# A change to a kernel

A Trainium2 kernel in raw Bass for eight cores. Each change is traced through the code before it is run; then its result is given, and at the end why.

## The inputs

From the reference program:

~~~python
kernel_name = 'mk_conv_preact_d2_conv_nchw128_67c502'
_drawn_inputs = setup_inputs
def setup_inputs(seed: int = 0):
    np.random.seed(seed)
    _w = jnp.asarray
    def _rec_inputs():
        import jax
        import jax.numpy as jnp
        _gk = jax.random.key(seed)
        x = -0.000125 + 0.9999 * jax.random.normal(jax.random.fold_in(_gk, 1), (16, 128, 128, 128), jnp.float32)
        return x
    x = _rec_inputs()
    def _L0_conv_setup():
        import jax, jax.numpy as jnp
        import numpy as np
        key = jax.random.key(seed)
        k1, k2 = jax.random.split(key)
        x = jax.random.normal(k1, (16, 128, 128, 128), dtype=jnp.float32)
        weight = jax.random.normal(k2, (128, 128, 3, 3), dtype=jnp.float32)
        return {'x': x, 'weight': weight}
    _L0_conv_all = _L0_conv_setup()
    _L0_conv_in = {k: v for k, v in _L0_conv_all.items() if k in ('weight', )}
    del _L0_conv_all
    def _L1_conv_setup():
        import jax, jax.numpy as jnp
        import numpy as np
        key = jax.random.key(seed)
        k1, k2 = jax.random.split(key)
        z_e = jax.random.normal(k1, (32, 128, 64, 64), dtype=jnp.float32)
        embedding = jax.random.normal(k2, (512, 128), dtype=jnp.float32)
        return {'z_e': z_e, 'embedding': embedding}
    _L1_conv_all = _L1_conv_setup()
    _L1_conv_in = {k: v for k, v in _L1_conv_all.items() if k in ('embedding', )}
    del _L1_conv_all
    return {
        "x": x,
        "L0_conv_weight": _L0_conv_in["weight"],
        "L1_conv_embedding": _L1_conv_in["embedding"],
    }
def setup_inputs(seed=0):
    import zlib
    import numpy as np
    out = dict(_drawn_inputs(seed))
    spreads = {}
    factors = {}
    for name, (base, spread) in spreads.items():
        noise = np.random.default_rng([zlib.crc32(name.encode()), seed]).standard_normal(out[name].shape)
        drawn = base * np.exp(spread * noise) if base else spread * noise
        out[name] = jnp.asarray(drawn.astype(out[name].dtype))
    for name, factor in factors.items():
        out[name] = (out[name] * factor).astype(out[name].dtype)
    return out
~~~

## The kernel

This version passes the check below.

~~~python
from contextlib import ExitStack
import numpy as np
import concourse.bass as bass
from concourse import mybir
F32 = mybir.dt.float32
F16 = mybir.dt.float16
I32 = mybir.dt.int32
U32 = mybir.dt.uint32
ALU = mybir.AluOpType
ACT = mybir.ActivationFunctionType
AX = mybir.AxisListType
P = 128
CORES = 8
IMGS, H, W = 16 // CORES, 128, 128
CODES = 512
BLOCKS = CODES // P
TAPS = 9
SEGS = 4
KW = 3
PROW = 2
COUPLES = 2 * PROW
ROWS = 4
CH = ROWS * W
TILES = CH // P
CPI = H // ROWS
PPI = CPI // 2
PAIRS = IMGS * PPI
HALO = 2
GROUP = 4
EPS = 1e-5
SLOTS = 2 * TILES
ADDS = (6, 4)
L_VQ = PPI + 2
L_OUT = L_VQ + 1
L_BN = PPI + 1
RING = PAIRS
EARLY = PPI + 2
LOADS = 4
ACT_PAIRS = tuple(range(0, PPI - 2, 2))
BN_PAIRS = [tuple(p for p in range(PPI) if m > 0 or p not in ACT_PAIRS) for m in range(IMGS)]
ACT_SHARE = len(ACT_PAIRS) / PPI
CODE_BUFFERS = 4
PLACES = 4
SCORE_BANKS = 3
SUM_BANKS = 3
FIRST_SUM = 2 * (PAIRS + 1 - L_OUT)
ALL_TILES = PAIRS * SLOTS
ZS = 64.0
WS = 256.0
C_ID, C_GRP = 0, P
C_ALL = 2 * P
SU_EMAX = 3
SU_SCALED = 16
SU_SEGS = SU_SCALED + 3
SU_DONE = SU_SEGS + 2 * KW
CODES_SPLIT = 8 + BLOCKS + TILES
CODES_DONE = CODES_SPLIT + 3 * BLOCKS + 1
GN_DVE = 8
GN_TURN = {(1, 0): 0, (1, 1): 1, (2, 0): 2, (2, 1): 3}
GN_SLOT = {(1, 1): {"means": (PPI - 3, 0), "sums": (PPI - 3, 6), "variance": (PPI - 2, 0), "root": (PPI - 2, 1),
                    "scalars": (PPI - 2, 3)},
           (2, 0): {"sums": (L_VQ - 2, 7), "variance": (L_VQ - 1, 0), "root": (L_VQ - 1, 1),
                    "scalars": (L_VQ - 1, 2)},
           (2, 1): {"sums": (PAIRS, 5), "variance": (PAIRS, 6), "root": (PAIRS, 7), "scalars": (PAIRS + 1, 0)}}
Z_LATE = (L_VQ - 1, 3)
def gn_now(part, t, j):
    for gn, slots in GN_SLOT.items():
        if slots.get(part) == (t, j):
            return gn
    return None
def adds(p, n=0):
    return ADDS[0] * min(p, PPI) + ADDS[1] * max(p - PPI, 0) + n
def constants():
    c = np.zeros((P, C_ALL), np.float32)
    c[:, C_ID:C_ID + P] = np.eye(P)
    c[:, C_GRP:C_GRP + P] = np.kron(np.eye(P // GROUP), np.full((GROUP, GROUP), 1.0 / GROUP))
    return c
def walk(step):
    stages = (("build", -1, PAIRS - 1), ("conv", 0, PAIRS), ("end", 1, PAIRS + 1), ("zb", -1, PAIRS - 2),
              ("vq", L_VQ, PAIRS + L_VQ), ("vq_next", L_VQ - 1, PAIRS + L_VQ - 1),
              ("out", L_OUT, PAIRS + L_OUT), ("out_late", L_OUT + 1, PAIRS + L_OUT + 1))
    for t in range(-1, PAIRS + L_OUT + 1):
        step(t, {stage for stage, lo, hi in stages if lo <= t < hi})
def tile_of(t, j):
    return SLOTS * (t - L_VQ) + j
def in_parts(p, h):
    return not (p + L_VQ > PAIRS or h == 0 or p == 0)
def parts_made(c, step=1):
    return sum(in_parts(n // 2, n % 2) for n in range(c - step, -1, -step))
def program(nc, x, weight, embedding, const, out):
    ctx = ExitStack()
    with ctx:
        def sb(name, shape, dt=F32):
            return ctx.enter_context(nc.sbuf_tensor(name, shape, dt))
        def pb(name, shape, dt=F32):
            return ctx.enter_context(nc.psum_tensor(name, shape, dt))
        def sem(name):
            return ctx.enter_context(nc.semaphore(name))
        ring = sb("ring", [P, RING, COUPLES, 2, W])
        cst = sb("cst", [P, C_ALL])
        id16 = sb("id16", [P, P], F16)
        grp_px = sb("grp_px", [P, P])
        m1 = sb("m1", [P, COUPLES, W])
        wT = sb("wT", [P, 2, SEGS * KW, P], F16)
        eT = sb("eT", [P, 2, CODES], F16)
        eR = sb("eR", [P, 2, BLOCKS, P], F16)
        code_bias = sb("code_bias", [P, CODES])
        zb = [sb(f"zb{k}", [P, 2 * COUPLES + HALO, W + HALO]) for k in range(2)]
        t32 = [sb(f"t32{k}", [P, COUPLES, W + HALO]) for k in range(2)]
        th = sb("th", [P, 2, SEGS, COUPLES, W + HALO], F16)
        junk = sb("junk", [P, 2 * CH], mybir.dt.bfloat16)
        z32v = [sb(f"z32v{h}", [P, CH]) for h in range(2)]
        eT32 = sb("eT32", [P, CODES])
        zv = [sb(f"zv{h}", [P, 2, CH], F16) for h in range(2)]
        scores = [sb(f"scores{q}", [P, CODES]) for q in range(TILES)]
        best = [sb(f"best{q}", [P, 8]) for q in range(TILES)]
        place = [sb(f"place{n}", [P, TILES, 8], U32) for n in range(PLACES)]
        codes = [sb(f"codes{n}", [P, TILES, P]) for n in range(CODE_BUFFERS)]
        bn = [sb(f"bn{m}", [P, 2 * len(BN_PAIRS[m]), 6]) for m in range(IMGS)]
        mix = sb("mix", [P, 8])
        stat = [None, sb("stat1", [P, 2, PPI, 1]), sb("stat2", [P, 2, PAIRS, 1])]
        neg_shift1 = [sb(f"neg_shift1{m}", [P, 1]) for m in range(IMGS)]
        neg_shift2 = [sb(f"neg_shift2{m}", [P, 1]) for m in range(IMGS)]
        gn_ab = [None] + [[sb(f"gn_ab{k}{m}", [P, 3]) for m in range(IMGS)] for k in (1, 2)]
        gt = sb("gt", [P, 16])
        small = sb("small", [P, 16])
        conv_scale = small[:, 0:1]
        code_scale = small[:, 1:2]
        neg_conv_scale = small[:, 3:4]
        conv_unscale = sb("conv_unscale", [P, 1])[:, :]
        def scratch(slot, shape):
            n = int(np.prod(shape))
            names = "abc"[:len(shape)]
            flat = ring[:, slot:slot + 2].rearrange("p s c e w -> p (s c e w)")[:, 0:n]
            return flat.rearrange(f"p ({' '.join(names)}) -> p {' '.join(names)}",
                                  **{k: v for k, v in zip(names[1:], shape[1:])})
        S0 = EARLY
        w_nat = scratch(S0, [P, TAPS])
        w_mid = scratch(S0 + 2, [KW, P])
        w_sum = scratch(S0 + 6, [KW, P])
        w_seg = scratch(S0 + 4, [SEGS * KW, P])
        e_nat = sb("e_nat", [P, BLOCKS, P])[:, :, :]
        e_sc = sb("e_sc", [P, BLOCKS, P])[:, :, :]
        diag = sb("diag", [P, BLOCKS, P])[:, :, :]
        ones = sb("ones", [P, P])[:, :]
        ps_m = [pb(f"ps_m{s}", [P, CH]) for s in range(SEGS)]
        ps_score = [pb(f"ps_score{k}", [P, CODES]) for k in range(SCORE_BANKS)]
        ps_code = pb("ps_code", [P, CH])
        ps_t16 = [ps[:, 0:P // 2].bitcast(F16) for ps in ps_score[1:3]]
        loaded = [sem(f"loaded{n}") for n in range(LOADS)]
        bn_done = sem("bn_done")
        mix_done = sem("mix_done")
        gathered = [sem(f"gathered{n}") for n in range(CODE_BUFFERS)]
        stored = [sem(f"stored{h}") for h in range(2)]
        stat_done = [None, sem("stat1_done"), sem("stat2_done")]
        zb_done = sem("zb_done")
        t32_done = sem("t32_done")
        thi_done = sem("thi_done")
        th_done = [sem(f"th_done{s}") for s in range(SEGS)]
        seg_done = sem("seg_done")
        x1_done = sem("x1_done")
        x_kept = sem("x_kept")
        m1_done = sem("m1_done")
        sum_begun = sem("sum_begun")
        shift_done = sem("shift_done")
        shift2_done = sem("shift2_done")
        shift_pe = sem("shift_pe")
        gn_means = sem("gn_means")
        z32v_done = sem("z32v_done")
        zhv_done = sem("zhv_done")
        zv_done = [sem(f"zv_done{h}") for h in range(2)]
        score_done = sem("score_done")
        best_done = sem("best_done")
        place_done = sem("place_done")
        code_done = sem("code_done")
        out_done = sem("out_done")
        gn_dve = sem("gn_dve")
        gn_pe = sem("gn_pe")
        gn_act = sem("gn_act")
        gn_scaled = sem("gn_scaled")
        gn_ready = [None, sem("gn_ready1"), sem("gn_ready2")]
        in_const, in_w, in_e = sem("in_const"), sem("in_w"), sem("in_e")
        su_dve = sem("su_dve")
        su_pe = sem("su_pe")
        su_pool = sem("su_pool")
        codes_dve = sem("codes_dve")
        codes_pe = sem("codes_pe")
        xp = x.rearrange("b c (k r) w -> c b k (r w)", r=2 * ROWS)
        ov = out.rearrange("b c (k r) w -> c b k (r w)", r=2 * ROWS)
        def pixels(pair):
            return ring[:, pair % RING, :, :, :].rearrange("p c e w -> p (c e w)")
        def slot(pair, h):
            return pixels(pair)[:, h * CH:(h + 1) * CH]
        def rows(pair, e):
            return ring[:, pair % RING, :, e, :]
        def seg_input(p, s):
            i, j, op = ((1, 2, ALU.add), (2, 1, ALU.subtract), (0, 2, ALU.subtract), (3, 1, ALU.subtract))[s]
            d = [zb[p % 2][:, 2 * (n // 2):2 * (n // 2) + 2 * COUPLES, :].rearrange(
                "p (k e) w -> p k e w", e=2)[:, :, n % 2, :] for n in (i, j)]
            return d[0], d[1], op
        def kept_scaled(p):
            return p >= PPI
        def begun_by_pe(y):
            return y == 0
        def couples(ps):
            return ps[:, :].rearrange("p (k w) -> p k w", w=W)
        def sum_bank(y):
            return ps_m[1 + y % SUM_BANKS][:, :] if y >= FIRST_SUM else ps_code[:, :]
        def gn_bank(gn):
            return ps_m[0] if gn == (2, IMGS - 1) else ps_code
        def wait_loaded(eng, p):
            eng.wait_ge(loaded[p % LOADS], 16 * (p // LOADS + 1))
        def wait_gathered(eng, c):
            eng.wait_ge(gathered[c % CODE_BUFFERS], 16 * TILES * (c // CODE_BUFFERS + 1))
        def transform(eng, p, s):
            if s == 0:
                eng.wait_ge(zb_done, 3 * (p + 1))
            if s >= 2:
                eng.wait_ge(th_done[s - 2], p + 1)
            elif p >= 1:
                eng.wait_ge(th_done[s + 2], p)
            a, b, op = seg_input(p, s)
            eng.tensor_tensor(t32[s % 2][:, :, :], a, b, op).then_inc(t32_done, 1)
        def lo(eng, p, s):
            eng.wait_ge(thi_done, SEGS * p + s + 1)
            eng.tensor_tensor(th[:, 1, s, :, :], t32[s % 2][:, :, :], th[:, 0, s, :, :],
                              ALU.subtract).then_inc(th_done[s], 1)
        def lo_vq(eng, p, h):
            eng.wait_ge(zhv_done, parts_made(2 * p + h) + 1)
            eng.tensor_tensor(zv[h][:, 1, :], z32v[h][:, :], zv[h][:, 0, :], ALU.subtract).then_inc(zv_done[h], 1)
        def lo_vq_on_dve(p, h):
            return in_parts(p, h)
        block = ctx.enter_context(nc.Block())
        @block.sync
        def _(sp):
            sp.dma_start(cst[:, :], const).then_inc(in_const, 16)
            sp.dma_start(w_nat.rearrange("p a b -> p (a b)"),
                         weight.rearrange("o c i j -> o (c i j)")).then_inc(in_w, 16)
            sp.dma_start(e_nat, embedding.rearrange("(b k) c -> k b c", k=P)).then_inc(in_e, 16)
            def load(p):
                if p >= LOADS:
                    sp.wait_ge(loaded[p % LOADS], 16 * (p // LOADS))
                sp.dma_start(pixels(p), xp[:, p // PPI, p % PPI, :]).then_inc(loaded[p % LOADS], 16)
            def store(p):
                sp.wait_ge(out_done, 2 * (p + 1))
                if p >= 2:
                    sp.wait_ge(stored[p % 2], 16 * (p // 2))
                sp.dma_start(ov[:, p // PPI, p % PPI, :], pixels(p)).then_inc(stored[p % 2], 16)
            for p in range(EARLY):
                load(p)
            sp.wait_ge(su_dve, SU_DONE)
            for p in range(EARLY, PAIRS):
                load(p)
            for p in range(PAIRS):
                store(p)
            for n in range(2):
                sp.wait_ge(stored[n], 16 * (PAIRS // 2))
        @block.scalar
        def _(act):
            def gn_root(gn):
                act.wait_ge(gn_dve, GN_DVE * GN_TURN[gn] + 3)
                nc.scalar.activation(gt[:, 6:7], gt[:, 5:6], ACT.Sqrt, scale=-1.0).then_inc(gn_act, 1)
            def stats1(p):
                i = ACT_PAIRS.index(p)
                for n in range(2):
                    if i > 0 or n == 1:
                        act.wait_ge(stat_done[1], 2 * i + n)
                    nc.scalar.activation(junk[:, :], pixels(p), (ACT.Identity, ACT.Square)[n],
                                         bias=neg_shift1[0][:, :], accum_out=stat[1][:, n, i, :]
                                         ).then_inc(stat_done[1], 1)
            def stats2(p, n):
                act.wait_ge(x1_done, adds(p + 1))
                if n == 0 and p % PPI == 0:
                    act.wait_ge(shift2_done, p // PPI + 1)
                if p > 0 or n == 1:
                    act.wait_ge(stat_done[2], 2 * p + n)
                else:
                    act.wait_ge(stat_done[1], 2 * len(ACT_PAIRS))
                nc.scalar.activation(junk[:, :], pixels(p), (ACT.Identity, ACT.Square)[n],
                                     bias=neg_shift2[p // PPI][:, :], accum_out=stat[2][:, n, p, :],
                                     scale=conv_scale if kept_scaled(p) else 1.0
                                     ).then_inc(stat_done[2], 1)
            def scalars(k, m):
                return dict(bias=gn_ab[k][m][:, 1:2], scale=gn_ab[k][m][:, 0:1])
            def z_conv(p):
                m, first = p // PPI, p % PPI == 0
                if first:
                    act.wait_ge(gn_ready[1], m + 1)
                if p >= 1:
                    act.wait_ge(zb_done, 3 * p)
                if p >= 2:
                    act.wait_ge(t32_done, SEGS * (p - 1))
                if first:
                    last = ring[:, (p + PPI - 1) % RING, COUPLES - 1, :, :]
                    nc.scalar.activation(zb[p % 2][:, 0:HALO, HALO:], last, ACT.Identity,
                                         **scalars(1, m)).then_inc(zb_done, 1)
                else:
                    nc.scalar.copy(zb[p % 2][:, 0:HALO, :], zb[(p - 1) % 2][:, 2 * COUPLES:, :]).then_inc(zb_done, 1)
                if p > 0:
                    act.wait_ge(zb_done, 3 * p + 1)
                    nc.scalar.activation(zb[p % 2][:, HALO:, HALO:],
                                         pixels(p).rearrange("p (r w) -> p r w", w=W), ACT.Identity,
                                         **scalars(1, m)).then_inc(zb_done, 1)
                act.wait_ge(zb_done, 3 * p + 2)
                r0 = 0 if first else HALO
                nc.scalar.copy(zb[p % 2][:, r0:, 0:HALO], zb[p % 2][:, r0:, W:]).then_inc(zb_done, 1)
            def hi(p, s):
                n = SEGS * p + s
                act.wait_ge(t32_done, n + 1)
                if p >= 1:
                    act.wait_ge(seg_done, n - SEGS + 1)
                nc.scalar.copy(th[:, 0, s, :, :], t32[s % 2][:, :, :]).then_inc(thi_done, 1)
            def z_vq(p, h):
                c, m = 2 * p + h, p // PPI
                act.wait_ge(gn_ready[2], m + 1)
                act.wait_ge(gn_scaled, m + 1)
                if c >= 2 and in_parts(p - 1, h):
                    act.wait_ge(zv_done[h], parts_made(c, 2))
                elif c >= 2:
                    act.wait_ge(score_done, TILES * (c - 1))
                unit = 2 if kept_scaled(p) else 0
                nc.scalar.activation(z32v[h][:, :], slot(p, h), ACT.Identity, bias=gn_ab[2][m][:, 1:2],
                                     scale=gn_ab[2][m][:, unit:unit + 1]).then_inc(z32v_done, 1)
            def hi_vq(p, h):
                c = 2 * p + h
                if c >= 2:
                    act.wait_ge(score_done, TILES * (c - 1))
                act.wait_ge(z32v_done, c + 1)
                nc.scalar.copy(zv[h][:, 0, :], z32v[h][:, :]).then_inc(zhv_done, 1)
            def keep_x(p, e):
                act.wait_ge(x1_done, adds(p - 1, 3 + e if kept_scaled(p - 1) else 5 + e))
                nc.scalar.mul(couples(ps_m[2 + e]), rows(p, e), conv_unscale).then_inc(x_kept, 1)
            def keep_m1(p):
                act.wait_ge(seg_done, SEGS * p + 1)
                if kept_scaled(p - 1):
                    act.wait_ge(x1_done, adds(p - 1, 2))
                nc.scalar.copy(m1[:, :, :], couples(ps_m[0])).then_inc(m1_done, 1)
            def begin_sum(y):
                if y < FIRST_SUM:
                    act.wait_ge(out_done, y)
                elif y < FIRST_SUM + SUM_BANKS:
                    act.wait_ge(x1_done, adds(PAIRS))
                else:
                    act.wait_ge(out_done, y - SUM_BANKS + 1)
                nc.scalar.mul(sum_bank(y), slot(y // 2, y % 2),
                              conv_scale if kept_scaled(y // 2) else 1.0).then_inc(sum_begun, 1)
            def keep_sum(y):
                act.wait_ge(code_done, y + 1)
                nc.scalar.copy(slot(y // 2, y % 2), sum_bank(y)).then_inc(out_done, 1)
            def step(t, on):
                z_late = t == Z_LATE[0]
                if t == -1:
                    z_conv(0)
                for j in range(SLOTS):
                    if j == 1 and "out_late" in on:
                        keep_sum(2 * (t - 1 - L_OUT) + 1)
                    if j == 1 and "conv" in on and kept_scaled(t):
                        keep_x(t, 1)
                    if j == 2 and "conv" in on and kept_scaled(t):
                        keep_m1(t)
                    if j == 7 and "build" in on and kept_scaled(t + 1):
                        keep_x(t + 1, 0)
                    if j in (1, 3) and "end" in on:
                        stats2(t - 1, j // 2)
                    if j in (3, 7) and "out" in on and not begun_by_pe(2 * (t - L_OUT) + j // 4):
                        begin_sum(2 * (t - L_OUT) + j // 4)
                    if j in (2, 3, 5, 7) and "build" in on:
                        hi(t + 1, {2: 0, 3: 1, 5: 2, 7: 3}[j])
                    if j == (7 if t == -1 else 4) and "zb" in on:
                        z_conv(t + 2)
                    if gn_now("root", t, j) is not None:
                        gn_root(gn_now("root", t, j))
                    if "vq_next" in on:
                        for h in range(2):
                            if j == (Z_LATE[1] if z_late else 2 + 4 * h):
                                z_vq(t + 1 - L_VQ, h)
                                if in_parts(t + 1 - L_VQ, h):
                                    hi_vq(t + 1 - L_VQ, h)
                    if j == 5 and "out" in on:
                        keep_sum(2 * (t - L_OUT))
            act.wait_ge(in_const, 16)
            act.wait_ge(shift_pe, 1)
            nc.scalar.mul(neg_shift1[0][:, :], ps_code[:, 0:1], -1.0).then_inc(shift_done, 1)
            act.wait_ge(shift_done, 1)
            for p in ACT_PAIRS:
                wait_loaded(act, p)
                stats1(p)
            gn_root((1, 0))
            walk(step)
        @block.gpsimd
        def _(pool):
            pool.wait_ge(su_dve, SU_EMAX)
            nc.gpsimd.partition_all_reduce(small[:, 9:10], small[:, 8:9], P,
                                           bass.bass_isa.ReduceOp.max).then_inc(su_pool, 1)
            def gather(i):
                c, q = i // TILES, i % TILES
                pool.wait_ge(place_done, i + 1)
                if c >= CODE_BUFFERS and q == 0:
                    pool.wait_ge(code_done, c - CODE_BUFFERS + 1)
                nc.gpsimd.indirect_dma_start(
                    codes[c % CODE_BUFFERS][:, q, :], None, embedding,
                    bass.IndirectOffsetOnAxis(ap=place[c % PLACES][:, q, 0:1], axis=0)
                    ).then_inc(gathered[c % CODE_BUFFERS], 16)
            def step(t, on):
                z_late = t == Z_LATE[0]
                for j in range(SLOTS):
                    if 0 <= tile_of(t, j) - 2 < ALL_TILES:
                        gather(tile_of(t, j) - 2)
                    if j == 0 and "conv" in on and t < L_VQ:
                        lo(pool, t, 3)
                    if j == 1 and t == -1:
                        pool.wait_ge(t32_done, 1)
                    turns = (0, 2, 4, 6) if "vq" in on else (1, 2, 4, 6)
                    if j in turns and "build" in on and (t, j) != (-1, 1):
                        transform(pool, t + 1, turns.index(j))
            walk(step)
        @block.tensor
        def _(pe):
            def group_shift(m):
                wait_loaded(pe, m * PPI)
                if m > 0:
                    pe.wait_ge(gn_ready[1], m)
                nc.tensor.matmul(ps_code[:, 4 * m:4 * m + 1], cst[:, C_GRP:C_GRP + P], pixels(m * PPI)[:, 0:1],
                                 start=True, stop=True).then_inc(shift_pe, 1)
            pe.wait_ge(in_const, 16)
            group_shift(0)
            pe.wait_ge(su_dve, SU_SEGS)
            for n in range(KW):
                for s in range(SEGS):
                    mm = nc.tensor.transpose(ps_m[n][:, s * P:(s + 1) * P], w_seg[:, SEGS * n + s, :],
                                             cst[:, C_ID:C_ID + P])
                mm.then_inc(su_pe, 1)
            pe.wait_ge(su_dve, SU_DONE)
            def turn_codes(b):
                pe.wait_ge(codes_dve, CODES_SPLIT + 3 * b)
                if b == BLOCKS:
                    for n in range(BLOCKS):
                        mm = nc.tensor.matmul(ps_score[0][:, n * P:(n + 1) * P], ones, diag[:, n, :],
                                              start=True, stop=True)
                    mm.then_inc(codes_pe, 1)
                    return
                for part in range(2):
                    nc.tensor.transpose(ps_t16[part], eR[:, part, b, :], id16[:, :]).then_inc(codes_pe, 1)
                nc.tensor.transpose(ps_score[0][:, b * P:(b + 1) * P], e_sc[:, b, :],
                                    cst[:, C_ID:C_ID + P]).then_inc(codes_pe, 1)
            def gn_sums(gn):
                n, m = gn
                if n == 1:
                    pe.wait_ge(gn_means, GN_TURN[gn] + 1)
                    mm = nc.tensor.matmul(gn_bank(gn)[:, 0:2], cst[:, C_GRP:C_GRP + P], gt[:, 2:4],
                                          start=True, stop=True)
                else:
                    pe.wait_ge(stat_done[2], 2 * PPI * (m + 1))
                    if gn_bank(gn) is ps_m[0]:
                        pe.wait_ge(m1_done, PPI)
                    mm = nc.tensor.matmul(gn_bank(gn)[:, 0:2 * PPI].rearrange("p (n k) -> p n k", k=PPI), grp_px[:, :],
                                          stat[2][:, :, m * PPI:(m + 1) * PPI, 0], start=True, stop=True)
                mm.then_inc(gn_pe, 1)
            products = [(j, wp, 0) for j in range(KW) for wp in range(2)] + [(j, 0, 1) for j in range(KW)]
            def segment(p, s, part):
                if part == 1:
                    pe.wait_ge(th_done[s], p + 1)
                else:
                    pe.wait_ge(thi_done, SEGS * p + s + 1)
                    if s >= 2 and kept_scaled(p):
                        pe.wait_ge(x_kept, 2 * (p - PPI) + s - 1)
                    elif s == 0 and p >= 1 and kept_scaled(p - 1):
                        pe.wait_ge(m1_done, p - PPI)
                    elif p >= 1:
                        pe.wait_ge(x1_done, adds(p - 1, ((2, 4, 5, 6), (0, 2))[kept_scaled(p - 1)][s]))
                for n in (range(2 * KW), range(2 * KW, len(products)))[part]:
                    j, wp, zp = products[n]
                    mm = nc.tensor.matmul(couples(ps_m[s]), wT[:, wp, KW * s + j, :],
                                          th[:, zp, s, :, HALO - j:HALO - j + W],
                                          start=(n == 0 and not (s >= 2 and kept_scaled(p))),
                                          stop=(n == len(products) - 1),
                                          skip_group_check=(s >= 2 and kept_scaled(p)))
                if part:
                    mm.then_inc(seg_done, 1)
            def score(i):
                c, q = i // TILES, i % TILES
                if i == 0:
                    pe.wait_ge(codes_dve, CODES_DONE)
                if q == 0 and in_parts(c // 2, c % 2):
                    pe.wait_ge(zv_done[c % 2], parts_made(c, 2) + 1)
                elif q == 0:
                    pe.wait_ge(z32v_done, c + 1)
                if i >= SCORE_BANKS:
                    pe.wait_ge(best_done, i - SCORE_BANKS + 1)
                tile = slice(q * P, (q + 1) * P)
                ps = ps_score[i % SCORE_BANKS][:, :]
                if not in_parts(c // 2, c % 2):
                    nc.tensor.matmul(ps, z32v[c % 2][:, tile], eT32[:, :], start=True, stop=True).then_inc(score_done, 1)
                    return
                z = zv[c % 2]
                nc.tensor.matmul(ps, z[:, 0, tile], eT[:, 0, :], start=True, stop=False)
                nc.tensor.matmul(ps, z[:, 0, tile], eT[:, 1, :], start=False, stop=False)
                nc.tensor.matmul(ps, z[:, 1, tile], eT[:, 0, :],
                                 start=False, stop=True).then_inc(score_done, 1)
            def begin_sum(y):
                nc.tensor.matmul(sum_bank(y), cst[:, C_ID:C_ID + P],
                                 slot(y // 2, y % 2), start=True, stop=False)
            def add_codes(y):
                if not begun_by_pe(y):
                    pe.wait_ge(sum_begun, y)
                wait_gathered(pe, y)
                for n in range(TILES):
                    mm = nc.tensor.matmul(sum_bank(y)[:, n * P:(n + 1) * P], codes[y % CODE_BUFFERS][:, n, :],
                                          cst[:, C_ID:C_ID + P], start=False, stop=(n == TILES - 1),
                                          skip_group_check=not begun_by_pe(y))
                mm.then_inc(code_done, 1)
            def step(t, on):
                for j in range(SLOTS):
                    if "conv" in on and t == L_VQ:
                        segment(t, j // 2, j % 2)
                    if "vq" in on:
                        score(tile_of(t, j))
                    if "out_late" in on and j == 1:
                        add_codes(2 * (t - 1 - L_OUT) + 1)
                    if "out" in on and j in (3, 7) and begun_by_pe(2 * (t - L_OUT) + j // 4):
                        begin_sum(2 * (t - L_OUT) + j // 4)
                    if "out" in on and j == 5:
                        add_codes(2 * (t - L_OUT))
                    if "conv" in on and t != L_VQ:
                        segment(t, j // 2, j % 2)
                    if gn_now("sums", t, j) is not None:
                        gn_sums(gn_now("sums", t, j))
                if 1 <= t <= BLOCKS + 1:
                    turn_codes(t - 1)
            def keep_busy(n):
                for _ in range(n):
                    nc.tensor.matmul(ps_m[3][:, :], wT[:, 0, 0, :], wT[:, 0, 0:TILES, :].rearrange("p a b -> p (a b)"),
                                     start=True, stop=True)
            wait_loaded(pe, PPI - 2)
            keep_busy(6)
            gn_sums((1, 0))
            keep_busy(9)
            group_shift(1)
            walk(step)
        @block.vector
        def _(dve):
            v = nc.vector
            links = [0]
            def bn_stats(p, h):
                m = p // PPI
                wait_loaded(dve, p)
                v.bn_stats(bn[m][:, 2 * BN_PAIRS[m].index(p % PPI) + h, :], slot(p, h)
                           ).then_inc(bn_done, 1)
            def bn_pair(p):
                for h in range(2):
                    bn_stats(p, h)
            def mix_sums():
                n = len(ACT_PAIRS)
                dve.wait_ge(stat_done[1], 2 * n)
                v.tensor_reduce(mix[:, 0:2], stat[1][:, :, 0:n, 0], AX.X, ALU.add).then_inc(mix_done, 1)
                dve.wait_ge(mix_done, 1)
                v.tensor_scalar(mix[:, 2:4], mix[:, 0:2], 1.0 / (H * W), None, ALU.mult).then_inc(mix_done, 1)
            def link(ins):
                links[0] += 1
                ins.then_inc(su_dve, 1)
                dve.wait_ge(su_dve, links[0])
            def scale_embedding():
                dve.wait_ge(in_const, 16)
                v.tensor_scalar(e_sc, e_nat, small[:, 7:8], None, ALU.mult).then_inc(codes_dve, 1)
                dve.wait_ge(codes_dve, 1)
                v.tensor_copy(eR[:, 0], e_sc).then_inc(codes_dve, 1)
                v.tensor_tensor(e_nat, e_sc, e_sc, ALU.mult).then_inc(codes_dve, 1)
                dve.wait_ge(codes_dve, 3)
                v.tensor_tensor(eR[:, 1], e_sc, eR[:, 0], ALU.subtract).then_inc(codes_dve, 1)
                v.tensor_reduce(small[:, 12:16], e_nat, AX.X, ALU.add).then_inc(codes_dve, 1)
                dve.wait_ge(codes_dve, 5)
                for b in range(BLOCKS):
                    v.tensor_scalar(diag[:, b, :], cst[:, C_ID:C_ID + P], small[:, 12 + b:13 + b],
                                    None, ALU.mult).then_inc(codes_dve, 1)
                v.memset(ones, 1.0).then_inc(codes_dve, 1)
                v.tensor_copy(id16[:, :], cst[:, C_ID:C_ID + P]).then_inc(codes_dve, 1)
                v.tensor_scalar(grp_px[:, :], cst[:, C_GRP:C_GRP + P], 1.0 / (H * W), None,
                                ALU.mult).then_inc(codes_dve, 1)
                for k in range(TILES):
                    v.memset(best[k][:, :], 3.0e38).then_inc(codes_dve, 1)
                dve.wait_ge(codes_dve, CODES_SPLIT)
            dve.wait_ge(in_w, 16)
            link(v.tensor_reduce(small[:, 4:5], w_nat.rearrange("p a b -> p (a b)"), AX.X, ALU.max,
                                 apply_absolute_value=True))
            dve.wait_ge(in_e, 16)
            link(v.tensor_reduce(small[:, 5:6], e_nat.rearrange("p a b -> p (a b)"), AX.X, ALU.max,
                                 apply_absolute_value=True))
            link(v.tensor_copy(small[:, 8:9], small[:, 5:6]))
            assert links[0] == SU_EMAX
            dve.wait_ge(su_pool, 1)
            link(v.tensor_copy(small[:, 5:6], small[:, 9:10]))
            link(v.tensor_scalar(small[:, 4:6], small[:, 4:6], 2.0 ** -80, 2.0 ** 80, ALU.max, ALU.min))
            link(v.tensor_scalar(small[:, 10:12].bitcast(I32), small[:, 4:6].bitcast(I32), 0x7F800000,
                                 None, ALU.bitwise_and))
            link(v.reciprocal(small[:, 6:8], small[:, 10:12]))
            link(v.tensor_scalar(small[:, 6:8], small[:, 6:8], WS, None, ALU.mult))
            link(v.tensor_scalar(conv_scale, small[:, 10:11], 1.0 / (WS * ZS), None, ALU.mult))
            link(v.tensor_scalar(neg_conv_scale, conv_scale, -1.0, None, ALU.mult))
            link(v.reciprocal(conv_unscale, conv_scale))
            link(v.tensor_scalar(code_scale, small[:, 11:12], 1.0 / WS, None, ALU.mult))
            link(v.tensor_scalar(small[:, 2:3], small[:, 11:12], -0.5 * ZS / WS, None, ALU.mult))
            taps = w_nat.rearrange("p c t -> p t c")
            f0, f1, f2 = (taps[:, KW * i:KW * i + KW, :] for i in (2, 1, 0))
            seg = [w_seg[:, KW * s:KW * s + KW, :] for s in range(SEGS)]
            v.tensor_scalar(seg[2], f0, small[:, 6:7], None, ALU.mult).then_inc(su_dve, 1)
            v.tensor_scalar(seg[3], f2, small[:, 6:7], None, ALU.mult).then_inc(su_dve, 1)
            v.tensor_scalar(w_mid, f1, small[:, 6:7], 0.5, ALU.mult, ALU.mult).then_inc(su_dve, 1)
            dve.wait_ge(su_dve, SU_SCALED)
            v.tensor_tensor(w_sum, seg[2], seg[3], ALU.add).then_inc(su_dve, 1)
            dve.wait_ge(su_dve, SU_SCALED + 1)
            v.scalar_tensor_tensor(seg[0], w_sum, 0.5, w_mid, ALU.mult, ALU.add).then_inc(su_dve, 1)
            v.scalar_tensor_tensor(seg[1], w_sum, 0.5, w_mid, ALU.mult, ALU.subtract).then_inc(su_dve, 1)
            for p in BN_PAIRS[0][:2]:
                for h in range(2):
                    bn_stats(p, h)
            for part in range(2):
                for n in range(KW):
                    turned = ps_m[n][:, :].rearrange("p (s o) -> p s o", o=P)
                    w_hi, w_lo = (wT[:, k, SEGS * n:SEGS * (n + 1), :] for k in range(2))
                    if part == 0:
                        dve.wait_ge(su_pe, n + 1)
                        v.tensor_copy(w_hi, turned).then_inc(su_dve, 1)
                    else:
                        dve.wait_ge(su_dve, SU_SEGS + n + 1)
                        v.tensor_tensor(w_lo, turned, w_hi, ALU.subtract).then_inc(su_dve, 1)
            for p in BN_PAIRS[0][2:5]:
                for h in range(2):
                    bn_stats(p, h)
            scale_embedding()
            for p in BN_PAIRS[0][5:-1]:
                for h in range(2):
                    bn_stats(p, h)
            mix_sums()
            for h in range(2):
                bn_stats(BN_PAIRS[0][-1], h)
            def keep_codes(b):
                for part in range(3 if b < BLOCKS else 1):
                    dve.wait_ge(codes_pe, 3 * b + part + 1)
                    if part == 2:
                        v.tensor_copy(eT32[:, b * P:(b + 1) * P], ps_score[0][:, b * P:(b + 1) * P]).then_inc(codes_dve, 1)
                    elif b < BLOCKS:
                        v.tensor_copy(eT[:, part, b * P:(b + 1) * P], ps_t16[part]).then_inc(codes_dve, 1)
                    else:
                        v.tensor_scalar(code_bias[:, :], ps_score[0][:, :], small[:, 2:3], None,
                                        ALU.mult).then_inc(codes_dve, 1)
            def gn_part(gn, part):
                k, m = gn
                base = GN_DVE * GN_TURN[gn]
                def col(n):
                    return gt[:, n:n + 1]
                def after(n):
                    dve.wait_ge(gn_dve, base + n)
                if part == "means":
                    dve.wait_ge(bn_done, 2 * sum(len(BN_PAIRS[n]) for n in range(m + 1)))
                    dve.wait_ge(shift_done, m + 1)
                    v.bn_aggr(mix[:, 4:6], bn[m][:, :, :]).then_inc(mix_done, 1)
                    dve.wait_ge(mix_done, 3 + 3 * m)
                    first = gt[:, 2:4] if m > 0 else mix[:, 6:8]
                    v.tensor_tensor(first[:, 0:1], mix[:, 4:5], neg_shift1[m][:, :], ALU.add).then_inc(mix_done, 1)
                    dve.wait_ge(mix_done, 4 + 3 * m)
                    square = v.scalar_tensor_tensor(first[:, 1:2], first[:, 0:1], first[:, 0:1], mix[:, 5:6],
                                                    ALU.mult, ALU.add)
                    if m > 0:
                        square.then_inc(gn_means, 1)
                    else:
                        square.then_inc(mix_done, 1)
                        dve.wait_ge(mix_done, 5)
                        v.scalar_tensor_tensor(gt[:, 2:4], mix[:, 6:8], 1.0 - ACT_SHARE, mix[:, 2:4],
                                               ALU.mult, ALU.add).then_inc(gn_means, 1)
                elif part == "variance":
                    sums = gn_bank(gn)
                    dve.wait_ge(gn_pe, GN_TURN[gn] + 1)
                    if k == 1:
                        v.tensor_copy(gt[:, 0:2], sums[:, 0:2]).then_inc(gn_dve, 1)
                    else:
                        v.tensor_reduce(gt[:, 0:2], sums[:, 0:2 * PPI].rearrange("p (n k) -> p n k", k=PPI),
                                        AX.X, ALU.add).then_inc(gn_dve, 1)
                    after(1)
                    v.scalar_tensor_tensor(col(4), col(0), col(0), col(1), ALU.mult,
                                           ALU.subtract).then_inc(gn_dve, 1)
                    after(2)
                    v.tensor_scalar(col(5), col(4), 0.0, EPS, ALU.min, ALU.subtract).then_inc(gn_dve, 1)
                    shift = neg_shift1[m] if k == 1 else neg_shift2[m]
                    v.scalar_tensor_tensor(col(10), col(0), -1.0, shift[:, :], ALU.mult,
                                           ALU.add).then_inc(gn_dve, 1)
                else:
                    if k == 1:
                        after(4)
                        v.tensor_copy(neg_shift2[m][:, :], col(10)).then_inc(shift2_done, 1)
                    dve.wait_ge(gn_act, GN_TURN[gn] + 1)
                    v.reciprocal(col(7), col(6)).then_inc(gn_dve, 1)
                    after(5)
                    v.scalar_tensor_tensor(col(8), col(7), col(5), col(7), ALU.mult, ALU.mult).then_inc(gn_dve, 1)
                    after(6)
                    v.tensor_scalar(col(9), col(8), 0.5, 1.5, ALU.mult, ALU.add).then_inc(gn_dve, 1)
                    after(7)
                    v.scalar_tensor_tensor(gn_ab[k][m][:, 0:1], col(9), ZS, col(7), ALU.mult,
                                           ALU.mult).then_inc(gn_dve, 1)
                    after(8)
                    v.tensor_tensor(gn_ab[k][m][:, 1:2], col(10), gn_ab[k][m][:, 0:1], ALU.mult
                                    ).then_inc(gn_ready[k], 1)
                    if k == 2:
                        v.tensor_scalar(gn_ab[k][m][:, 2:3], gn_ab[k][m][:, 0:1], conv_scale, None,
                                        ALU.mult).then_inc(gn_scaled, 1)
            def z_rows_0():
                dve.wait_ge(gn_ready[1], 1)
                v.tensor_scalar(zb[0][:, HALO:, HALO:], pixels(0).rearrange("p (r w) -> p r w", w=W),
                                gn_ab[1][0][:, 0:1], gn_ab[1][0][:, 1:2], ALU.mult, ALU.add).then_inc(zb_done, 1)
            def top(i):
                c, q = i // TILES, i % TILES
                dve.wait_ge(score_done, i + 1)
                if c >= 1:
                    dve.wait_ge(place_done, i - TILES + 1)
                if i == 0:
                    dve.wait_ge(codes_dve, CODES_DONE)
                v.tensor_tensor_reduce(scores[q][:, :], ps_score[i % SCORE_BANKS][:, :],
                                       code_bias[:, :], 1.0, -3.0e38, ALU.add, ALU.max,
                                       best[q][:, 0:1]).then_inc(best_done, 1)
            def find(i):
                c, q = i // TILES, i % TILES
                dve.wait_ge(best_done, i + 1)
                if q == 0 and c >= PLACES:
                    wait_gathered(dve, c - PLACES)
                v.max_index(place[c % PLACES][:, q, :], best[q][:, :],
                            scores[q][:, :]).then_inc(place_done, 1)
            def add(p, s, e, turn):
                dve.wait_ge(seg_done, SEGS * p + s + 1)
                if turn > 2:
                    dve.wait_ge(x1_done, adds(p, turn - 2))
                v.scalar_tensor_tensor(rows(p, e), couples(ps_m[s]),
                                       neg_conv_scale if e == 1 and s == 1 else conv_scale, rows(p, e),
                                       ALU.mult, ALU.add).then_inc(x1_done, 1)
            def add_middle(p, e):
                dve.wait_ge(seg_done, SEGS * p + 2)
                dve.wait_ge(m1_done, p - PPI + 1)
                dve.wait_ge(x_kept, 2 * (p - PPI) + 1 + e)
                v.tensor_tensor(rows(p, e), m1[:, :, :], couples(ps_m[1]), (ALU.add, ALU.subtract)[e]
                                ).then_inc(x1_done, 1)
            def add_edge(p, e):
                dve.wait_ge(seg_done, SEGS * p + 3 + e)
                dve.wait_ge(x1_done, adds(p, 1 + e))
                v.tensor_tensor(rows(p, e), rows(p, e), couples(ps_m[2 + e]), ALU.add).then_inc(x1_done, 1)
            def step(t, on):
                for j in range(SLOTS):
                    i = tile_of(t, j)
                    if "vq" in on:
                        top(i)
                    if 0 <= i - 1 < ALL_TILES:
                        find(i - 1)
                    if j == 0 and "end" in on:
                        add_edge(t - 1, 1) if kept_scaled(t - 1) else add(t - 1, 3, 1, 6)
                    if j == 2 and "conv" in on and not kept_scaled(t):
                        add(t, 0, 0, 1)
                        add(t, 0, 1, 2)
                    if j == 4 and "conv" in on and kept_scaled(t):
                        add_middle(t, 0)
                        add_middle(t, 1)
                    if j == 4 and "conv" in on and not kept_scaled(t):
                        add(t, 1, 0, 3)
                        add(t, 1, 1, 4)
                    if j == 6 and "conv" in on:
                        add_edge(t, 0) if kept_scaled(t) else add(t, 2, 0, 5)
                    if j in (3, 5, 7) and "build" in on:
                        lo(dve, t + 1, (j - 3) // 2)
                    if j == 1 and "conv" in on and t >= L_VQ:
                        lo(dve, t, 3)
                    if j == 1 and t >= 0 and t + L_BN + 2 < PAIRS:
                        bn_pair(t + L_BN + 2)
                    if j == 7 and "vq_next" in on and lo_vq_on_dve(t + 1 - L_VQ, 1):
                        lo_vq(dve, t + 1 - L_VQ, 1)
                    for part in ("means", "variance", "scalars"):
                        if gn_now(part, t, j) is not None:
                            gn_part(gn_now(part, t, j), part)
                    if t == -1 and j == 0:
                        z_rows_0()
                        transform(dve, 0, 0)
                    if t == -1 and j in (3, 5, 7):
                        bn_pair(PPI + (j - 3) // 2)
                if t == 0:
                    dve.wait_ge(shift_pe, IMGS)
                    v.tensor_scalar(neg_shift1[1][:, :], ps_code[:, 4:5], -1.0, None, ALU.mult).then_inc(shift_done, 1)
                if 1 <= t <= BLOCKS + 1:
                    keep_codes(t - 1)
            for part in ("means", "variance", "scalars"):
                gn_part((1, 0), part)
            walk(step)
def kernel(x, L0_conv_weight, L1_conv_embedding):
    import concourse.bacc as bacc
    from concourse.bass_utils import run_bass_kernel_spmd
    nc = bacc.Bacc("TRN2", target_bir_lowering=False, num_devices=1)
    args = [nc.dram_tensor(f"in_{name}", shape, F32, kind="ExternalInput").ap()
            for name, shape in (("x", (IMGS,) + tuple(x.shape[1:])), ("weight", L0_conv_weight.shape),
                                ("embedding", L1_conv_embedding.shape), ("const", (P, C_ALL)))]
    args.append(nc.dram_tensor("out_0", (IMGS,) + tuple(x.shape[1:]), F32, kind="ExternalOutput").ap())
    program(nc, *args)
    x = np.asarray(x)
    shared = {"in_weight": np.ascontiguousarray(L0_conv_weight),
              "in_embedding": np.ascontiguousarray(L1_conv_embedding), "in_const": constants()}
    in_maps = [dict(shared, in_x=np.ascontiguousarray(x[IMGS * c:IMGS * (c + 1)]))
               for c in range(CORES)]
    r = run_bass_kernel_spmd(nc, in_maps, core_ids=list(range(CORES)))
    return np.concatenate([r.results[c]["out_0"] for c in range(CORES)], axis=0)
~~~

## The check

Each version is built for the chip and then run in the instruction-level simulator with its race detector on. The run must end, and the outputs must be finite and agree with the reference within bounds. A version can fail by a data race, a semaphore race, a deadlock, NaN or inf, wrong values, a read of memory that it has not written, or a refusal by the build. The simulator fills memory that was never written with NaN and refuses most reads of bytes that still belong to an earlier tile. The race detector takes semaphore waits and drains, with what follows from them, as order. Queue order serves between TensorE's matmuls and transposes, except in the row-tile case below; on another engine it does not order a compute instruction's write after an earlier compute instruction's read, whatever the distance. It also counts as data races, when nothing orders them, two engines on one PSUM bank and 32-partition quadrant, reads included; two matmuls from different row tiles of one tiling mode into one bank and quadrant; and two Pool instructions in which different Q7 cores both read or both write the same 16 partitions, the cores being counted from each operand's start partition. A wait on an engine's compute instruction covers its earlier compute instructions. Most reads of SBUF or PSUM bytes last written under another tensor's name are refused, padding included.

## Change 1, to the kernel above

~~~diff
--- before.py
+++ after.py
@@ -174,6 +174,10 @@
         place_done = sem("place_done")
         code_done = sem("code_done")
         out_done = sem("out_done")
+        last_gathered = [sem(f"last_gathered{q}") for q in range(TILES)]
+        last_codes = sem("last_codes")
+        last_kept = sem("last_kept")
+        last_stored = sem("last_stored")
         gn_dve = sem("gn_dve")
         gn_pe = sem("gn_pe")
         gn_act = sem("gn_act")
@@ -251,10 +255,18 @@
             sp.wait_ge(su_dve, SU_DONE)
             for p in range(EARLY, PAIRS):
                 load(p)
-            for p in range(PAIRS):
+            for p in range(PAIRS - 1):
                 store(p)
+            last = ov[:, (PAIRS - 1) // PPI, (PAIRS - 1) % PPI, :]
+            sp.wait_ge(out_done, 2 * PAIRS - 1)
+            sp.dma_start(last[:, 0:CH], slot(PAIRS - 1, 0)).then_inc(last_stored, 16)
             for n in range(2):
-                sp.wait_ge(stored[n], 16 * (PAIRS // 2))
+                sp.wait_ge(last_kept, n + 1)
+                sp.dma_start(last[:, CH + n * CH // 2:CH + (n + 1) * CH // 2],
+                             slot(PAIRS - 1, 1)[:, n * CH // 2:(n + 1) * CH // 2]).then_inc(last_stored, 16)
+            for n in range(2):
+                sp.wait_ge(stored[n], 16 * ((PAIRS - n) // 2))
+            sp.wait_ge(last_stored, 3 * 16)
         @block.scalar
         def _(act):
             def gn_root(gn):
@@ -345,6 +357,12 @@
                 nc.scalar.mul(sum_bank(y), slot(y // 2, y % 2),
                               conv_scale if kept_scaled(y // 2) else 1.0).then_inc(sum_begun, 1)
             def keep_sum(y):
+                if y == 2 * PAIRS - 1:
+                    for n in range(2):
+                        half = slice(n * CH // 2, (n + 1) * CH // 2)
+                        act.wait_ge(last_codes, n + 1)
+                        nc.scalar.copy(slot(y // 2, y % 2)[:, half], sum_bank(y)[:, half]).then_inc(last_kept, 1)
+                    return
                 act.wait_ge(code_done, y + 1)
                 nc.scalar.copy(slot(y // 2, y % 2), sum_bank(y)).then_inc(out_done, 1)
             def step(t, on):
@@ -400,7 +418,7 @@
                 nc.gpsimd.indirect_dma_start(
                     codes[c % CODE_BUFFERS][:, q, :], None, embedding,
                     bass.IndirectOffsetOnAxis(ap=place[c % PLACES][:, q, 0:1], axis=0)
-                    ).then_inc(gathered[c % CODE_BUFFERS], 16)
+                    ).then_inc(last_gathered[q] if c == 2 * PAIRS - 1 else gathered[c % CODE_BUFFERS], 16)
             def step(t, on):
                 z_late = t == Z_LATE[0]
                 for j in range(SLOTS):
@@ -503,12 +521,19 @@
             def add_codes(y):
                 if not begun_by_pe(y):
                     pe.wait_ge(sum_begun, y)
-                wait_gathered(pe, y)
+                last = y == 2 * PAIRS - 1
+                if not last:
+                    wait_gathered(pe, y)
                 for n in range(TILES):
+                    if last:
+                        pe.wait_ge(last_gathered[n], 16)
                     mm = nc.tensor.matmul(sum_bank(y)[:, n * P:(n + 1) * P], codes[y % CODE_BUFFERS][:, n, :],
                                           cst[:, C_ID:C_ID + P], start=False, stop=(n == TILES - 1),
                                           skip_group_check=not begun_by_pe(y))
-                mm.then_inc(code_done, 1)
+                    if last and n % 2 == 1:
+                        mm.then_inc(last_codes, 1)
+                if not last:
+                    mm.then_inc(code_done, 1)
             def step(t, on):
                 for j in range(SLOTS):
                     if "conv" in on and t == L_VQ:
~~~

### Trace

1. Hunks, in the diff's order.
 - Seven new semaphores: `last_gathered[0..3]`, `last_codes`, `last_kept`, `last_stored`.
 - SP: `store(p)` now runs for p = 0..30. Pair 31 goes out as three DMAs, the first after `out_done` 63 and the other two after `last_kept` 1 and 2. The final waits on `stored` change, and one on `last_stored` is added.
 - ACT `keep_sum(63)`: two copies of 256 columns each from `sum_bank(63)`, after `last_codes` 1 and 2, raising `last_kept`.
 - Pool: the four gathers of c = 63 raise `last_gathered[q]` instead of `gathered[3]`.
 - PE `add_codes(63)`: a wait per tile, with `last_codes` raised after n = 1 and n = 3 and no `code_done`.

2. Constants. CH = 512, TILES = 4, PPI = 16, PAIRS = 32, L_VQ = 18, L_OUT = 19. FIRST_SUM = 2·(33−19) = 28. The last y is 63, so `y == 2 * PAIRS - 1` means y = 63. `sum_bank(63)` is `ps_m[1 + 63 % 3]` = `ps_m[1]`, since 63 % 3 = 0. Its shape is [128, 512] fp32, 2048 bytes per partition, which is exactly one bank across all four quadrants.

3. Semaphore supply. The existing ones come to 53: 4 `loaded`, 4 `gathered`, 2 `stored`, 4 `th_done`, 2 `zv_done`, and the rest single or in pairs. With 7 more it is 60, far from 256. No SBUF or PSUM is added.

4. Does any wait still need an increment that has been removed?
 - `code_done` now ends at 63. Its highest waits are in `keep_sum(62)`, `act.wait_ge(code_done, y + 1)` = 63, and in `gather` at c = 63, which needs 60. Both are met.
 - `gathered[3]` loses c = 63. Its highest users are `wait_gathered(pe, 59)`, which needs 64·15 = 960, and `wait_gathered(dve, c - PLACES)` with c = 63, which also names 59. Chunks 3, 7, ..., 59 are 15 chunks and give 960. Met.
 - `out_done` ends at 63. `begin_sum(63)` waits for 63 − 3 + 1 = 61, `store(30)` for 62, and the new SP wait for 2·32 − 1 = 63. Met.

5. Final store counts. Even pairs 0..30 are 16 stores, and `16 * ((32 - 0) // 2)` = 256. Odd pairs 1..29 are 15 stores, and `16 * ((32 - 1) // 2)` = 240. Both match exactly. `last_stored` takes three DMAs of 16 and is waited on only at 48, the full total, so no partial completion can satisfy the wait early.

6. Do the three output pieces cover pair 31 once? `last[:, 0:CH]` is 0..511, then CH + n·256 gives 512..767 and 768..1023. The sources are `slot(31, 0)` and the two 256-column halves of `slot(31, 1)`. They are disjoint and complete. The first DMA waits for `out_done` 63, which includes `keep_sum(62)`. The other two follow `last_kept` 1 and 2, one ACT copy each. The SBUF side is ordered.

7. Gathers for the last chunk. i = 252..255 gives c = 63 and q = 0..3. Each writes `codes[3][:, q, :]`, previously read by `add_codes(59)`, and the wait `code_done` ≥ 60 at q = 0 covers that. PE reads tile n after `last_gathered[n]` reaches 16, the full DMA count with one DMA per semaphore. The index reads of `place[3]` follow `place_done`. No stale read here.

8. The seed and the accumulation. ACT's `begin_sum(63)` writes `ps_m[1]` after `out_done` 61, and the PE waits for `sum_begun` 63. Increments run over y = 1..63, so 63 means y = 63 itself has finished. Earlier matmuls had written all 512 columns of this bank, so the bits are set and `start=False` adds. `keep_sum(60)`, the bank's previous reader, is ACT's own earlier copy and is covered by the `out_done` wait. No fault in the values.

9. When is the first half read? Does anything keep the PE off the bank while ACT reads it? At t = 51, j = 1 the PE issues:
 - wait `last_gathered[0]`, matmul into columns 0..127 of `ps_m[1]`;
 - wait `last_gathered[1]`, matmul into 128..255, `mm.then_inc(last_codes, 1)`, giving 1;
 - wait `last_gathered[2]` ≥ 16, matmul into 256..383;
 - wait `last_gathered[3]` ≥ 16, matmul into 384..511, giving `last_codes` 2.
 ACT at the same t and j runs `act.wait_ge(last_codes, n + 1)` with n = 0, then `nc.scalar.copy(slot(y // 2, y % 2)[:, half], sum_bank(y)[:, half])`, which reads columns 0..255 of `ps_m[1]`.
 Once `last_codes` is 1, ACT's read may start, and the PE's third matmul may start as soon as `last_gathered[2]` stands at 16. The columns differ, 0..255 against 256..383, but the bank and all four quadrants are the same.

10. Could a wait on the PE side close this indirectly? The PE would have to wait for `last_kept` 1, and only SP waits on `last_kept`. `last_gathered[2]` comes from the gather of i = 254, which needs `place_done` 255 from the vector engine. Neither Pool nor the vector engine waits on anything that ACT raises after its first-half copy. So no chain runs from ACT's read to the PE's n = 2 and n = 3 matmuls, and none runs from those matmuls to the read, because `last_codes` 1 comes before them. Disjoint columns do not help: the Trainium skill's PSUM page says that two engines on one bank and quadrant collide, whatever the address, with TensorE writes against ScalarE reads among the measured pairs. In the passing version `code_done` was raised only after n = 3, so all four writes preceded the read.

11. The second copy waits for `last_codes` 2, after the last matmul, and is ordered. The other sums in `ps_m`, y = 28..62, keep their single `code_done` gate and rotate over three banks, so they gain no such overlap.

12. Could something else be met earlier? The counts of steps 4 and 5 leave no deadlock, the operands are ordinary fp32 slices already legal for ACT and DMA, and no name is read before it is written. The only fault is at y = 63: ACT's read of `ps_m[1]` columns 0..255 is unordered against the PE's writes to columns 256..511 of that bank. The missing ordering does not depend on timing, so the race detector should report a PSUM bank conflict.

Verdict before the run: it fails with a data race (chance of passing: 4 in 100).

### Result

The version failed with a data race.

~~~text
PsumBankConflict: PSUM bank conflict (core 0): Activation READ(ps_m1) and the earlier PE WRITE(ps_m1) both use PSUM bank 1, partitions 0-31, and nothing orders them: the earlier instruction is PE instruction #1825 and engine Activation is only synchronized with PE instructions through #1824.
Prior Instruction I-5801 :  PE Matmult wait:S[last_gathered2]>=16 out=[dt.float32@ps_m1_set+256:[[512, 128], [1, 128]]] in=[dt.float32@cst_set:[[256, 128], [1, 128]], dt.float32@codes3_set+256:[[512, 128], [1, 128]]] start_tensor_calc=False stop_tensor_calc=False tile_size=(128, 128) tile_position=(0, 0) 
Current Instruction I-1719 : ACT TensorCopy wait:S[last_codes]>=1 out=[dt.float32@ring_set+32256:[[32768, 128], [1, 256]]] in=[dt.float32@ps_m1_set:[[512, 128], [1, 256]]]  update:S[last_kept]++1
~~~

## Trying a fix

Step 9 found this fault. The message's PE write at ps_m1_set+256, after `last_gathered2` >= 16, is the n = 2 matmul; the Activation read after `last_codes` >= 1 is the first copy. A repair must make that matmul wait for `last_kept` 1, the order step 10 missed.

~~~diff
--- before.py
+++ after.py
@@ -528,4 +528,6 @@
                     if last:
                         pe.wait_ge(last_gathered[n], 16)
+                        if n == 2:
+                            pe.wait_ge(last_kept, 1)
                     mm = nc.tensor.matmul(sum_bank(y)[:, n * P:(n + 1) * P], codes[y % CODE_BUFFERS][:, n, :],
                                           cst[:, C_ID:C_ID + P], start=False, stop=(n == TILES - 1),
~~~

The first copy raises `last_kept` to 1 when it completes, so the n = 2 and n = 3 matmuls now follow its read, and the second copy still follows `last_codes` 2. No cycle arises: that copy needs only `last_codes` 1, raised by n = 1, which stands before the new wait. The early half store stays. No memory or semaphore is added. The remaining risk is a hidden fault in the three stores that share `last_stored`, which is waited on only at 48. Chance of passing: 93 in 100.

The patched version passed the check.

The pass confirms that the new wait closes the fault in the simulator; the patched version was not run on a chip. It is a cure: the matmul n = 2, and n = 3 behind it, now follow the first copy. It gives up their overlap with that copy and keeps the early first half. "the order step 10 missed" misleads: step 10 found that this order was absent. Nor must a repair take this form: a first copy that waits for `last_codes` 2 would also be ordered, but would give up the early first half. The sums y = 28..62 need no mending.

## Why change 1 failed

The deciding rule is in the Trainium skill's PSUM page: two engines that access one bank and quadrant at the same time conflict, whatever the columns, so something must order them. Before the change, `code_done` was raised only after n = 3 and `keep_sum` waited for it.

A chip can be harmed too: the page measures TensorE writes against ScalarE reads raising `PSUM_COLLISION`, with wrong data read. Whether they overlap in this kernel was not run.

The trace in hindsight. The trace's forecast was right. Steps 9 and 10 decided it, and both hold. The patched version keeps the split gathers, the three DMAs and the final counts 256, 240 and 48, so its pass supports steps 4 to 8 as far as the simulator goes.

To carry over. When one completion signal over a PSUM bank is split so that a reader can start early, check whether the TensorE still writes other columns of that bank and quadrant after the early signal, and whether those writes are ordered after the early read.
